# A change to a kernel

A Trainium2 kernel in raw Bass. Each change is traced through the code before it is run; then its result is given, and at the end why.

## The kernel

This version passes the check below.

~~~python
from contextlib import ExitStack
from itertools import accumulate
import concourse.bass as bass
from concourse import mybir
B, F, D = 2048, 26, 128
H1, H2 = 512, 256
NPAIR = F * (F - 1) // 2
ONE_HOT = (1, 3, 4, 5, 6, 10, 12, 14)
ROWS = 1000
GATHERED = tuple(f for f in range(F) if f not in ONE_HOT)
NO, NG = len(ONE_HOT), len(GATHERED)
COLUMNS = GATHERED + ONE_HOT
CH = 256
NCH = B // CH
TILES = CH // 128
GROUPS = CH // 4
FW = F + 1
KT = 8
KP = ROWS // KT
SPLIT = KP // 16 * 16
PW = 32 + FW
TILE_W = 128 // 2 * PW
ET_TILES = 3
PHASE = [(step[0], int(step[1:])) for step in (
    "T0 G4 O4 G5 T1 O5 G6 T2 O6 G7 T3 A0 A1 O7 T4 A2 A3 T5 Z0 Z1 Z2 G0 "
    "T6 L0 G1 T7 G2 L1 G3 T8 O0 L2 T9 O1 T10 O2 L3 T11 O3").split()]
def later(kind, n):
    if kind == "O" and n < UNITS // 2:
        return 1
    return -1 if kind in "AZL" or kind == "G" and n >= G_STEPS // 2 else 0
TR_TABLES = 3
TR_HALF = NG // TR_TABLES
TR_SLOTS = TILES * TR_HALF
PAIRS = NO // 2
UNITS = NO
G_STEPS = 8
G_GROUPS = GROUPS // G_STEPS
ID_RING = 2
OH_RING = KT
ROW_RING = 8
STAGES = 4
LANDED = 16 * TR_TABLES
A_BANKS = -(-F // 8)
PLAN = [(kind, p + later(kind, n), n) for p in range(-1, NCH + 1) for kind, n in PHASE
        if 0 <= p + later(kind, n) < NCH]
STARTED = [x for x in PLAN if x[0] == "T" or x[0] == "O" and x[2] % 2 == 0]
EMPTIED = {(kind, c, n - n % 2 if kind == "O" else n): i for i, (kind, c, n) in enumerate(
    x for x in PLAN if x[0] == "T" or x[0] == "O" and x[2] % 2 == 1)}
SLOT = {x: i for i, x in enumerate(STARTED)}
PACKS = [(i // 8, (i, i + 2), i // 4 * 4 + 1 + i % 2) for i in range(F - 2) if i % 4 < 2] + \
    [(A_BANKS - 1, (i,), i + 1) for i in (F - 2, F - 1)]
PACK_AT = list(accumulate([len(cols) * (FW - f) for _, cols, f in PACKS], initial=0))
KZ = -(-PACK_AT[-1] // 128)
ZW = KZ * 128
A_USES = A_BANKS + KZ
M_USES = 4
W_LOADS = 16 * (KZ + 6)
W_READY = 3 + 2 * (1 + KZ)
def z_inputs():
    rows = []
    for _, cols, f in PACKS:
        for i in cols:
            for j in range(f, FW):
                if j == F:
                    rows.append(D + COLUMNS[i])
                elif j > i:
                    a, b = sorted((COLUMNS[i], COLUMNS[j]))
                    rows.append(D + F + a * (F - 1) - a * (a - 1) // 2 + b - a - 1)
                else:
                    rows.append(-1)
    return rows + [-1] * (ZW - len(rows))
def wait(eng, sem, value):
    if value > 0:
        eng.wait_ge(sem, value)
def dlrm_tower(nc, dense_t, ids_gather, ids_one_hot, tables, w1_dense, w1_z, b1, w2, b2, w3, out):
    f32, f32r, i32 = mybir.dt.float32, mybir.dt.float32r, mybir.dt.int32
    ALU, ACT = mybir.AluOpType, mybir.ActivationFunctionType
    ctx = ExitStack()
    with ctx:
        def sb(name, shape, dt=f32):
            return ctx.enter_context(nc.sbuf_tensor(name, shape, dt))
        def banks(name, n):
            return [ctx.enter_context(nc.psum_tensor(f"{name}{i}", [128, 512], f32)) for i in range(n)]
        def sem(name):
            return ctx.enter_context(nc.semaphore(name))
        ident = sb("ident", [128, 128])
        first_row = sb("first_row", [128, 1])
        table_hi = sb("table_hi", [128, NO, KT, D], f32r)
        table_lo = sb("table_lo", [128, NO, KT, D], f32r)
        idx = sb("idx", [128, NCH * TILES * NG], i32)
        rows = sb("rows", [128, ROW_RING, TR_TABLES, D])
        idb = sb("idb", [128, ID_RING, 2, CH], i32)
        one_hot = sb("one_hot", [128, OH_RING, 2, CH], f32r)
        xt = [sb(f"xt{i}", [128, CH]) for i in range(2)]
        et = sb("et", [128, ET_TILES * TILE_W])
        gram = sb("gram", [128, GROUPS * F])
        spare = et[:, (ET_TILES - 1) * TILE_W:]
        staging = [spare[:, n * KT * D:(n + 1) * KT * D] for n in range(STAGES - 1)] + [gram[:, 0:KT * D]]
        table = [staging[n % STAGES].rearrange("p (k d) -> p k d", k=KT) for n in range(NO)]
        w2_raw = staging[0]
        w1_again = staging[1][:, 0:H1]
        z = sb("z", [128, 4, ZW])
        x_parts = [sb(f"x_{part}", [128, CH], f32r) for part in ("hi", "lo")]
        zt_parts = [sb(f"zt_{part}", [128, KZ, CH], f32r) for part in ("hi", "lo")]
        h1_parts = [sb(f"h1_{part}", [128, H1 // 128, CH], f32r) for part in ("hi", "lo")]
        h2 = sb("h2", [128, H2 // 128, CH])
        y = h2[0:1, 0, :]
        w1_parts = [sb(f"w1_{part}", [128, 1 + KZ, H1], f32r) for part in ("hi", "lo")]
        flat_z = z[:, :, :].rearrange("p a b -> p (a b)")
        w1_raw = [flat_z[:, i * H1:(i + 1) * H1] for i in range(KZ)] + [staging[1][:, H1:2 * H1]]
        w2_parts = [sb(f"w2_{part}", [128, H1 // 128, H2], f32r) for part in ("hi", "lo")]
        w3s = sb("w3s", [128, H2 // 128])
        b1s = sb("b1s", [128, H1 // 128])
        b2s = sb("b2s", [128, H2 // 128])
        et_ps = banks("et_ps", 2)
        g_ps = banks("g_ps", 2)
        a_ps = banks("a_ps", 2)
        m_ps = banks("m_ps", 2)
        idx_in = [sem(f"idx_in{i}") for i in range(2)]
        idb_in = [sem(f"idb_in{i}") for i in range(ID_RING)]
        table_in = [sem(f"table_in{n}") for n in range(NO)]
        xt_in = [sem(f"xt_in{i}") for i in range(2)]
        w_in = sem("w_in")
        consts = sem("consts")
        table_hi_done = sem("table_hi_done")
        table_lo_done = sem("table_lo_done")
        w_ready = sem("w_ready")
        z_cleared = sem("z_cleared")
        pads_cleared = sem("pads_cleared")
        rows_in = [sem(f"rows_in{j}") for j in range(ROW_RING)]
        oh_ready = sem("oh_ready")
        oh_used = sem("oh_used")
        t_done = sem("t_done")
        et_copied = sem("et_copied")
        xt_copied = sem("xt_copied")
        g_done = sem("g_done")
        g_copied = sem("g_copied")
        a_done = sem("a_done")
        a_free = sem("a_free")
        zt_hi_done = sem("zt_hi_done")
        x_hi_done = sem("x_hi_done")
        x_split = sem("x_split")
        m_done = sem("m_done")
        m_free = sem("m_free")
        h1_split = sem("h1_split")
        y_out = sem("y_out")
        waits_apart = sem("waits_apart")
        block = ctx.enter_context(nc.Block())
        def apart(eng):
            eng.sem_inc(waits_apart, 1)
        def et_ap(tile, at, dims):
            a = et[:, tile % ET_TILES * TILE_W + at:]
            return bass.AP(a.tensor, a.offset, [a.ap[0]] + dims)
        def et_fields(tile, f, n):
            return et_ap(tile, f, [[1, n], [PW, 64], [32, 2]])
        @block.sync
        def _(sp):
            def load_ids(pair):
                wait(sp, oh_ready, (pair - ID_RING + 1) * KT)
                c, i = divmod(pair, PAIRS)
                src = ids_one_hot[c:c + 1, 2 * i:2 * i + 2, :]
                sp.dma_start(idb[:, pair % ID_RING, :, :], src.broadcast_to([128, 2, CH]))\
                    .then_inc(idb_in[pair % ID_RING], 16)
            def load_dense(c):
                wait(sp, xt_copied, c - 1)
                wait(sp, x_split, c - 1)
                sp.dma_start(xt[c % 2][:, :], dense_t[:, c * CH:(c + 1) * CH]).then_inc(xt_in[c % 2], 16)
            first = TILES * NG
            sp.dma_start(idx[:, 0:first], ids_gather[:, 0:first]).then_inc(idx_in[0], 16)
            load_ids(0)
            for n, f in enumerate(ONE_HOT):
                if n >= STAGES:
                    sp.wait_ge(table_lo_done, n - STAGES + 1)
                src = tables[f].rearrange("(p k) d -> p k d", k=KT)
                sp.dma_start(table[n][0:SPLIT], src[0:SPLIT]).then_inc(table_in[n], 16)
                sp.dma_start(table[n][SPLIT:KP], src[SPLIT:KP]).then_inc(table_in[n], 16)
                if n == 1:
                    sp.dma_start(idx[:, first:], ids_gather[:, first:]).then_inc(idx_in[1], 16)
                    load_ids(1)
                if n == STAGES - 1:
                    load_dense(0)
                    load_dense(1)
                    for k in range(KZ):
                        src = w1_z[(k - 1) * 128:k * 128, :] if k else w1_dense[0:D, :]
                        sp.dma_start(w1_raw[k], src).then_inc(w_in, 16)
                    sp.dma_start(b1s[:, :], b1).then_inc(w_in, 16)
                    sp.dma_start(b2s[:, :], b2).then_inc(w_in, 16)
                    sp.dma_start(w3s[:, :], w3).then_inc(w_in, 16)
            load_ids(2)
            sp.wait_ge(table_lo_done, STAGES + 2)
            sp.dma_start(w1_again, w1_dense[D:, :]).then_inc(w_in, 16)
            sp.dma_start(w1_raw[KZ], w1_z[(KZ - 1) * 128:, :]).then_inc(w_in, 16)
            sp.dma_start(w2_raw.rearrange("p (k n) -> p k n", n=H2), w2.rearrange("(k p) n -> p k n", p=128))\
                .then_inc(w_in, 16)
            for pair in range(3, NCH * PAIRS):
                load_ids(pair)
                if pair % PAIRS == 0 and pair // PAIRS >= 2:
                    load_dense(pair // PAIRS)
        @block.gpsimd
        def _(pool):
            nc.gpsimd.memset(ident[:, :], 0.0).then_inc(consts, 1)
            nc.gpsimd.iota(first_row[:, :], [[0, 1]], base=0, channel_multiplier=KT,
                           allow_small_or_imprecise_dtypes=True).then_inc(consts, 1)
            pool.wait_ge(consts, 2)
            nc.gpsimd.affine_select(out=ident[:, :], in_=ident[:, :], compare_op=ALU.not_equal, fill=1.0,
                                    base=0, pattern=[[-1, 128]], channel_multiplier=1).then_inc(consts, 1)
            pool.wait_ge(idx_in[0], 16)
            for i in range(NCH * TR_SLOTS):
                if i == TR_SLOTS:
                    pool.wait_ge(idx_in[1], 16)
                wait(pool, t_done, i - ROW_RING + 1)
                apart(pool)
                tile, j = divmod(i, TR_HALF)
                for n in range(TR_TABLES):
                    k = j * TR_TABLES + n
                    nc.gpsimd.indirect_dma_start(
                        out=rows[:, i % ROW_RING, n, :], out_offset=None, in_=tables[GATHERED[k]],
                        in_offset=bass.IndirectOffsetOnAxis(idx[:, tile * NG + k:tile * NG + k + 1], 0))\
                        .then_inc(rows_in[i % ROW_RING], 16)
        @block.scalar
        def _(act):
            act.sem_inc(m_free, 2)
            def table_hi_part(n):
                act.wait_ge(table_in[n], 32)
                nc.scalar.copy(table_hi[0:KP, n], table[n][0:KP]).then_inc(table_hi_done, 1)
            for n in range(STAGES):
                table_hi_part(n)
            for kind, c, n in PLAN:
                if kind == "O" and n == 0:
                    wait(act, g_done, (c - 1) * G_STEPS + G_STEPS // 2)
                    if c == 1:
                        act.wait_ge(table_lo_done, NO)
                        act.wait_ge(w_ready, W_READY)
                    act.wait_ge(xt_in[c % 2], (c // 2 + 1) * 16)
                    for t in range(TILES):
                        src = xt[c % 2][:, t * 128:(t + 1) * 128].rearrange("d (u s) -> d u s", s=2)
                        last = nc.scalar.copy(et_ap(TILES * c + t, F, [[PW, 64], [32, 2]]), src)
                    last.then_inc(xt_copied, 1)
                if kind == "O" and n % 2 == 1:
                    act.wait_ge(oh_used, (c * PAIRS + n // 2 + 1) * KT)
                    src = et_ps[SLOT["O", c, n - 1] % 2][:, :].rearrange("d (f t u s) -> d t f u s", f=2, t=TILES, s=2)
                    for t in range(TILES):
                        last = nc.scalar.copy(et_fields(TILES * c + t, NG + n - 1, 2), src[:, t])
                    last.then_inc(et_copied, 1)
                    if c == 0 and STAGES + n < NO:
                        table_hi_part(STAGES + n - 1)
                        table_hi_part(STAGES + n)
                if kind == "T":
                    act.wait_ge(t_done, c * TR_SLOTS + n + 1)
                    src = et_ps[SLOT["T", c, n] % 2][:, 0:TR_TABLES * 128]
                    nc.scalar.copy(et_fields(TILES * c + n // TR_HALF, n % TR_HALF * TR_TABLES, TR_TABLES),
                                   src.rearrange("d (f u s) -> d f u s", f=TR_TABLES, s=2)).then_inc(et_copied, 1)
                if kind == "L" and n < 2:
                    if c == 0 and n == 0:
                        act.wait_ge(w_in, W_LOADS)
                    act.wait_ge(m_done, c * M_USES + n + 1)
                    wait(act, y_out, c * 16)
                    wait(act, h1_split, c * 2 + n)
                    for m in (2 * n, 2 * n + 1):
                        for dst in (h1_parts[0][:, m, :], h2[:, m % 2, :]):
                            last = nc.scalar.activation(dst, m_ps[n][:, m % 2 * CH:m % 2 * CH + CH], ACT.Relu,
                                                        bias=b1s[:, m:m + 1])
                    last.then_inc(m_free, 1)
                if kind == "Z":
                    act.wait_ge(a_done, c * A_USES + A_BANKS + n + 1)
                    src = a_ps[(c * A_USES + A_BANKS + n) % 2][:, 0:CH].rearrange("z (q g) -> z q g", q=4)
                    nc.scalar.copy(zt_parts[0][:, n, :].rearrange("z (g q) -> z q g", q=4), src)\
                        .then_inc(zt_hi_done, 1)
                if kind == "L" and n == 2:
                    act.wait_ge(m_done, c * M_USES + 3)
                    act.wait_ge(h1_split, c * 2 + 2)
                    for m in range(2):
                        last = nc.scalar.activation(h2[:, m, :], m_ps[0][:, m * CH:(m + 1) * CH], ACT.Relu,
                                                    bias=b2s[:, m:m + 1])
                    last.then_inc(m_free, 1)
                if kind == "L" and n == 3:
                    act.wait_ge(m_done, c * M_USES + 4)
                    nc.scalar.copy(y, m_ps[1][0:1, 0:CH]).then_inc(m_free, 1)
                    act.wait_ge(m_free, c * M_USES + 4 + 2)
                    act.dma_start(out[:, c * CH:(c + 1) * CH], y).then_inc(y_out, 16)
            act.wait_ge(y_out, NCH * 16)
        @block.vector
        def _(dve):
            dve.sem_inc(a_free, 2)
            def clear_pads(tile):
                nc.vector.memset(et_ap(tile, FW, [[PW, 64], [1, 32 - FW]]), 0.0).then_inc(pads_cleared, 1)
            for bank in g_ps:
                nc.vector.memset(bank[:, :], 0.0).then_inc(pads_cleared, 1)
            for tile in range(ET_TILES - 1):
                clear_pads(tile)
            def split_parts(parts, src, hi_done, count, done):
                hi, lo = parts
                nc.vector.tensor_copy(hi, src).then_inc(hi_done, 1)
                dve.wait_ge(hi_done, count)
                nc.vector.tensor_tensor(lo, src, hi.bitcast(f32), ALU.subtract).then_inc(done, 1)
            def table_lo_part(n):
                dve.wait_ge(table_hi_done, n + 1)
                nc.vector.tensor_tensor(table_lo[0:KP, n], table[n][0:KP], table_hi[0:KP, n].bitcast(f32),
                                        ALU.subtract).then_inc(table_lo_done, 1)
            def build(unit):
                pair, half = divmod(unit, 2)
                if half == 0:
                    dve.wait_ge(idb_in[pair % ID_RING], (pair // ID_RING + 1) * 16)
                for k in range(half * KT // 2, (half + 1) * KT // 2):
                    at = pair * KT + k
                    wait(dve, oh_used, at - OH_RING + 1)
                    nc.vector.tensor_scalar(one_hot[0:KP, at % OH_RING, :, :], idb[0:KP, pair % ID_RING, :, :],
                                            first_row[0:KP, 0:1], float(k), ALU.subtract, ALU.is_equal)\
                        .then_inc(oh_ready, 1)
                if half == 1 and pair + 1 < PAIRS:
                    table_lo_part(2 * pair + 2)
                    table_lo_part(2 * pair + 3)
            def split_weights():
                dve.wait_ge(w_in, W_LOADS)
                split_parts([t[:, :, :] for t in w2_parts], w2_raw.rearrange("p (k n) -> p k n", n=H2),
                            w_ready, 1, w_ready)
                nc.vector.tensor_tensor(w1_raw[0], w1_raw[0], w1_again, ALU.add).then_inc(w_ready, 1)
                dve.wait_ge(w_ready, 3)
                for k in range(1 + KZ):
                    split_parts([t[:, k, :] for t in w1_parts], w1_raw[k], w_ready, 2 * k + 4, w_ready)
                dve.wait_ge(w_ready, W_READY)
                nc.vector.memset(z[0:GROUPS, :, PACK_AT[-1]:ZW], 0.0).then_inc(z_cleared, 1)
                clear_pads(ET_TILES - 1)
            dve.wait_ge(consts, 3)
            table_lo_part(0)
            table_lo_part(1)
            build(0)
            for kind, c, n in PLAN:
                a_bank = a_ps[(c * A_USES + (A_BANKS if kind == "Z" else 0) + n) % 2]
                if kind == "O" and c * UNITS + n + 1 < NCH * UNITS:
                    build(c * UNITS + n + 1)
                if kind == "G":
                    dve.wait_ge(g_done, c * G_STEPS + n + 1)
                    dst = gram[:, :].rearrange("p (f g) -> p g f", f=F)[:, n * G_GROUPS:(n + 1) * G_GROUPS, :]
                    src = g_ps[n % 2][:, 0:G_GROUPS * 2 * F].rearrange("p (g s f) -> p g s f", s=2, f=F)
                    for q in range(4):
                        at = slice(32 * q, 32 * q + 32)
                        last = nc.vector.tensor_copy(dst[at], src[at, :, q % 2, :])
                    last.then_inc(g_copied, 1)
                    if c == 0 and n == G_STEPS // 2 - 1:
                        split_weights()
                    if n == G_STEPS // 2:
                        wait(dve, m_done, (c - 1) * M_USES + 2)
                        dve.wait_ge(xt_in[c % 2], (c // 2 + 1) * 16)
                        split_parts([t[:, :] for t in x_parts], xt[c % 2][:, :], x_hi_done, c + 1, x_split)
                if kind == "A":
                    dve.wait_ge(a_done, c * A_USES + n + 1)
                    for at, (bank, cols, f) in zip(PACK_AT, PACKS):
                        if bank == n:
                            half = cols[0] % 2 * GROUPS
                            i = cols[0] % 8 // 2
                            dst = z[0:GROUPS, :, at:at + len(cols) * (FW - f)]
                            src = a_bank[half:half + GROUPS, :].rearrange("g (i q f) -> g i q f", i=4, q=4)
                            last = nc.vector.tensor_copy(
                                dst.rearrange("g q (i f) -> g i q f", i=len(cols)),
                                src[:, i:i + len(cols), :, f:FW])
                    last.then_inc(a_free, 1)
                if kind == "Z":
                    dve.wait_ge(zt_hi_done, c * KZ + n + 1)
                    hi, lo = [t[:, n, :].rearrange("z (g q) -> z q g", q=4) for t in zt_parts]
                    nc.vector.tensor_tensor(lo, a_bank[:, 0:CH].rearrange("z (q g) -> z q g", q=4),
                                            hi.bitcast(f32), ALU.subtract).then_inc(a_free, 1)
                if kind == "L" and n < 2:
                    dve.wait_ge(m_free, c * M_USES + n + 1 + 2)
                    half = slice(2 * n, 2 * n + 2)
                    nc.vector.tensor_tensor(h1_parts[1][:, half, :], h2[:, :, :],
                                            h1_parts[0][:, half, :].bitcast(f32), ALU.subtract)\
                        .then_inc(h1_split, 1)
        @block.tensor
        def _(pe):
            pe.wait_ge(consts, 3)
            for kind, c, n in PLAN:
                if kind in "TO" and (kind == "T" or n % 2 == 0) and SLOT[kind, c, n] >= 2:
                    pe.wait_ge(et_copied, EMPTIED[STARTED[SLOT[kind, c, n] - 2]] + 1)
                if kind == "T":
                    i = c * TR_SLOTS + n
                    ps = et_ps[SLOT["T", c, n] % 2]
                    pe.wait_ge(rows_in[i % ROW_RING], (i // ROW_RING + 1) * LANDED)
                    for k in range(TR_TABLES):
                        last = nc.tensor.transpose(ps[:, k * 128:(k + 1) * 128], rows[:, i % ROW_RING, k, :], ident[:, :])
                    last.then_inc(t_done, 1)
                if kind == "O":
                    pair = c * PAIRS + n // 2
                    ps = et_ps[SLOT["O", c, n - n % 2] % 2]
                    for k in range(n % 2 * KT // 2, (n % 2 + 1) * KT // 2):
                        at = pair * KT + k
                        pe.wait_ge(oh_ready, at + 1)
                        for j in range(2):
                            for part in (table_hi, table_lo):
                                last = nc.tensor.matmul(ps[:, j * CH:(j + 1) * CH], part[0:KP, n // 2 * 2 + j, k, :],
                                                        one_hot[0:KP, at % OH_RING, j, :],
                                                        start=k == j == 0 and part is table_hi,
                                                        stop=k == KT - 1 and j == 1 and part is table_lo)
                        last.then_inc(oh_used, 1)
                if kind == "G":
                    if c == 0 and n == 0:
                        pe.wait_ge(pads_cleared, 2 + ET_TILES - 1)
                    if c == 1 and n == 0:
                        pe.wait_ge(pads_cleared, 2 + ET_TILES)
                    if n % (G_STEPS // 2) == 0:
                        slot = (n // (G_STEPS // 2) + 1) * TR_HALF - 1
                        pe.wait_ge(et_copied, max(EMPTIED["T", c, slot], EMPTIED["O", c, NO - 2]) + 1)
                        pe.wait_ge(xt_copied, c + 1)
                    wait(pe, g_copied, c * G_STEPS + n - 1)
                    tile = TILES * c + n // (G_STEPS // 2)
                    for grp in range(G_GROUPS):
                        for t in range(2):
                            at = ((n % (G_STEPS // 2) * G_GROUPS + grp) * 2 + t) * PW
                            last = nc.tensor.matmul(
                                g_ps[n % 2][64 * t:64 * t + PW, grp * 2 * F:(grp + 1) * 2 * F],
                                et_ap(tile, at, [[1, PW]]), et_ap(tile, at, [[32, 2], [1, F]]), start=True, stop=True)
                    last.then_inc(g_done, 1)
                if kind == "A":
                    if n == 0:
                        pe.wait_ge(g_copied, (c + 1) * G_STEPS)
                    pe.wait_ge(a_free, c * A_USES + n + 1)
                    a_bank = a_ps[(c * A_USES + n) % 2]
                    apart(pe)
                    for i in range(8 * n, min(8 * n + 8, F), 2):
                        last = nc.tensor.transpose(a_bank[:, i % 8 * 64:i % 8 * 64 + 128],
                                                   gram[:, i * GROUPS:(i + 2) * GROUPS], ident[:, :])
                    last.then_inc(a_done, 1)
                if kind == "Z":
                    pe.wait_ge(z_cleared, 1)
                    pe.wait_ge(a_free, c * A_USES + A_BANKS + max(n + 1, 2))
                    apart(pe)
                    a_bank = a_ps[(c * A_USES + A_BANKS + n) % 2]
                    for q in range(4):
                        last = nc.tensor.transpose(a_bank[:, q * GROUPS:(q + 1) * GROUPS],
                                                   z[0:GROUPS, q, n * 128:(n + 1) * 128],
                                                   ident[0:GROUPS, 0:GROUPS])
                    last.then_inc(a_done, 1)
                if kind == "L" and n < 2:
                    if c == 0 and n == 0:
                        pe.wait_ge(w_ready, W_READY)
                    pe.wait_ge(m_free, c * M_USES + n + 1)
                    pe.wait_ge(x_split, c + 1)
                    for m in (2 * n, 2 * n + 1):
                        dst = m_ps[n][:, m % 2 * CH:m % 2 * CH + CH]
                        for k in range(1 + KZ):
                            if m == 0 and k > 0:
                                pe.wait_ge(a_free, c * A_USES + A_BANKS + k + 2)
                            for a, b in ((0, 0), (1, 0), (0, 1)):
                                rhs = zt_parts[b][:, k - 1, :] if k else x_parts[b][:, :]
                                last = nc.tensor.matmul(dst, w1_parts[a][:, k, m * 128:(m + 1) * 128],
                                                        rhs, start=k == 0 and (a, b) == (0, 0),
                                                        stop=k == KZ and (a, b) == (0, 1))
                    last.then_inc(m_done, 1)
                if kind == "L" and n == 2:
                    pe.wait_ge(m_free, c * M_USES + 2 + 1)
                    for m in range(2):
                        for k in range(4):
                            if m == 0 and k % 2 == 0:
                                pe.wait_ge(h1_split, c * 2 + k // 2 + 1)
                            for a, b in ((0, 0), (1, 0), (0, 1)):
                                last = nc.tensor.matmul(m_ps[0][:, m * CH:(m + 1) * CH],
                                                        w2_parts[a][:, k, m * 128:(m + 1) * 128],
                                                        h1_parts[b][:, k, :],
                                                        start=k == 0 and (a, b) == (0, 0),
                                                        stop=k == 3 and (a, b) == (0, 1))
                    last.then_inc(m_done, 1)
                if kind == "L" and n == 3:
                    pe.wait_ge(m_free, c * M_USES + 3 + 2)
                    for k in range(H2 // 128):
                        last = nc.tensor.matmul(m_ps[1][0:1, 0:CH], w3s[:, k:k + 1], h2[:, k, :],
                                                start=k == 0, stop=k == H2 // 128 - 1)
                    last.then_inc(m_done, 1)
def kernel(**inputs):
    import numpy as np
    import concourse.bacc as bacc
    from concourse.bass_utils import run_bass_kernel_spmd
    nc = bacc.Bacc("TRN2", target_bir_lowering=False, num_devices=1)
    arrays = {}
    def give(name, a):
        a = np.ascontiguousarray(a)
        arrays[name] = a
        return nc.dram_tensor(name, a.shape, mybir.dt.from_np(a.dtype), kind="ExternalInput").ap()
    ids = np.asarray(inputs["ids"])
    gather = ids[:, list(GATHERED)].reshape(NCH * TILES, 128, NG).transpose(1, 0, 2).reshape(128, NCH * TILES * NG)
    one_hot = ids[:, list(ONE_HOT)].reshape(NCH, CH, NO).transpose(0, 2, 1)
    w1 = np.asarray(inputs["W_top1"])
    z_rows = np.array(z_inputs())
    w1_z = np.zeros((ZW, H1), w1.dtype)
    w1_z[z_rows >= 0] = w1[z_rows[z_rows >= 0]]
    args = [
        give("dense_t", np.asarray(inputs["r_dense_features"]).T),
        give("ids_gather", gather),
        give("ids_one_hot", one_hot),
        [give(f"tbl_{f}_in", np.asarray(inputs[f"tbl_{f}"])) for f in range(F)],
        give("w1_dense", np.concatenate([w1[:D], w1[D + F + NPAIR:]])),
        give("w1_z", w1_z),
        give("b1", np.asarray(inputs["b_top1"]).reshape(H1 // 128, 128).T),
        give("w2", np.asarray(inputs["W_top2"])),
        give("b2", np.asarray(inputs["b_top2"]).reshape(H2 // 128, 128).T),
        give("w3", np.asarray(inputs["W_top3"]).reshape(H2 // 128, 128).T),
    ]
    out = nc.dram_tensor("out", (1, B), mybir.dt.float32, kind="ExternalOutput").ap()
    dlrm_tower(nc, *args, out)
    r = run_bass_kernel_spmd(nc, [arrays], core_ids=[0])
    return r.results[0]["out"].reshape(B, 1)
~~~

## The check

Each version is built for the chip and then run in the instruction-level simulator with its race detector on. The run must end, and the outputs must be finite and agree with the reference within bounds. A version can fail by a data race, a semaphore race, a deadlock, NaN or inf, wrong values, a read of memory that it has not written, or a refusal by the build. The simulator fills memory that was never written with NaN and refuses most reads of bytes that still belong to an earlier tile.

## Change 1, to the kernel above

~~~diff
--- before.py
+++ after.py
@@ -5,7 +5,7 @@
 B, F, D = 2048, 26, 128
 H1, H2 = 512, 256
 NPAIR = F * (F - 1) // 2
-ONE_HOT = (1, 3, 4, 5, 6, 10, 12, 14)
+ONE_HOT = (1, 3, 4, 5, 6, 10, 12, 14, 16, 17)
 ROWS = 1000
 GATHERED = tuple(f for f in range(F) if f not in ONE_HOT)
 NO, NG = len(ONE_HOT), len(GATHERED)
@@ -18,26 +18,26 @@
 KT = 8
 KP = ROWS // KT
 SPLIT = KP // 16 * 16
-PW = 32 + FW
-TILE_W = 128 // 2 * PW
+TILE_W = 128 * FW
 ET_TILES = 3
 PHASE = [(step[0], int(step[1:])) for step in (
-    "T0 G4 O4 G5 T1 O5 G6 T2 O6 G7 T3 A0 A1 O7 T4 A2 A3 T5 Z0 Z1 Z2 G0 "
-    "T6 L0 G1 T7 G2 L1 G3 T8 O0 L2 T9 O1 T10 O2 L3 T11 O3").split()]
+    "T0 O5 G4 G5 T1 O6 G6 G7 O7 T2 A0 A1 T3 O8 A2 A3 O9 Z0 Z1 "
+    "T4 Z2 G0 G1 G2 G3 L0 O0 T5 O1 L1 T6 O2 T7 L2 O3 L3 O4").split()]
 def later(kind, n):
-    if kind == "O" and n < UNITS // 2:
+    if kind == "O" and n < AHEAD:
         return 1
     return -1 if kind in "AZL" or kind == "G" and n >= G_STEPS // 2 else 0
-TR_TABLES = 3
+AHEAD = 5
+TR_TABLES = 4
 TR_HALF = NG // TR_TABLES
 TR_SLOTS = TILES * TR_HALF
 PAIRS = NO // 2
-UNITS = NO
 G_STEPS = 8
-G_GROUPS = GROUPS // G_STEPS
+G_BANKS = 4
+G_GROUPS = GROUPS // G_BANKS
 ID_RING = 2
-OH_RING = KT
-ROW_RING = 8
+OH_RING = 12
+ROW_RING = 6
 STAGES = 4
 LANDED = 16 * TR_TABLES
 A_BANKS = -(-F // 8)
@@ -90,15 +90,16 @@
         idx = sb("idx", [128, NCH * TILES * NG], i32)
         rows = sb("rows", [128, ROW_RING, TR_TABLES, D])
         idb = sb("idb", [128, ID_RING, 2, CH], i32)
-        one_hot = sb("one_hot", [128, OH_RING, 2, CH], f32r)
+        one_hot = sb("one_hot", [128, OH_RING, CH], f32r)
         xt = [sb(f"xt{i}", [128, CH]) for i in range(2)]
         et = sb("et", [128, ET_TILES * TILE_W])
         gram = sb("gram", [128, GROUPS * F])
         spare = et[:, (ET_TILES - 1) * TILE_W:]
         staging = [spare[:, n * KT * D:(n + 1) * KT * D] for n in range(STAGES - 1)] + [gram[:, 0:KT * D]]
         table = [staging[n % STAGES].rearrange("p (k d) -> p k d", k=KT) for n in range(NO)]
-        w2_raw = staging[0]
-        w1_again = staging[1][:, 0:H1]
+        w2_raw = staging[(NO - 4) % STAGES]
+        w1_late = staging[(NO - 2) % STAGES]
+        w1_again = w1_late[:, 0:H1]
         z = sb("z", [128, 4, ZW])
         x_parts = [sb(f"x_{part}", [128, CH], f32r) for part in ("hi", "lo")]
         zt_parts = [sb(f"zt_{part}", [128, KZ, CH], f32r) for part in ("hi", "lo")]
@@ -107,7 +108,7 @@
         y = h2[0:1, 0, :]
         w1_parts = [sb(f"w1_{part}", [128, 1 + KZ, H1], f32r) for part in ("hi", "lo")]
         flat_z = z[:, :, :].rearrange("p a b -> p (a b)")
-        w1_raw = [flat_z[:, i * H1:(i + 1) * H1] for i in range(KZ)] + [staging[1][:, H1:2 * H1]]
+        w1_raw = [flat_z[:, i * H1:(i + 1) * H1] for i in range(KZ)] + [w1_late[:, H1:2 * H1]]
         w2_parts = [sb(f"w2_{part}", [128, H1 // 128, H2], f32r) for part in ("hi", "lo")]
         w3s = sb("w3s", [128, H2 // 128])
         b1s = sb("b1s", [128, H1 // 128])
@@ -126,7 +127,7 @@
         table_lo_done = sem("table_lo_done")
         w_ready = sem("w_ready")
         z_cleared = sem("z_cleared")
-        pads_cleared = sem("pads_cleared")
+        g_cleared = sem("g_cleared")
         rows_in = [sem(f"rows_in{j}") for j in range(ROW_RING)]
         oh_ready = sem("oh_ready")
         oh_used = sem("oh_used")
@@ -148,15 +149,14 @@
         block = ctx.enter_context(nc.Block())
         def apart(eng):
             eng.sem_inc(waits_apart, 1)
-        def et_ap(tile, at, dims):
-            a = et[:, tile % ET_TILES * TILE_W + at:]
-            return bass.AP(a.tensor, a.offset, [a.ap[0]] + dims)
+        def et_tile(tile):
+            return et[:, tile % ET_TILES * TILE_W:(tile % ET_TILES + 1) * TILE_W]
         def et_fields(tile, f, n):
-            return et_ap(tile, f, [[1, n], [PW, 64], [32, 2]])
+            return et_tile(tile).rearrange("d (b f) -> d f b", f=FW)[:, f:f + n, :]
         @block.sync
         def _(sp):
             def load_ids(pair):
-                wait(sp, oh_ready, (pair - ID_RING + 1) * KT)
+                wait(sp, oh_ready, (pair - ID_RING + 1) * 2 * KT)
                 c, i = divmod(pair, PAIRS)
                 src = ids_one_hot[c:c + 1, 2 * i:2 * i + 2, :]
                 sp.dma_start(idb[:, pair % ID_RING, :, :], src.broadcast_to([128, 2, CH]))\
@@ -171,6 +171,8 @@
             for n, f in enumerate(ONE_HOT):
                 if n >= STAGES:
                     sp.wait_ge(table_lo_done, n - STAGES + 1)
+                if n in (6, 8):
+                    load_ids(n // 2 - 1)
                 src = tables[f].rearrange("(p k) d -> p k d", k=KT)
                 sp.dma_start(table[n][0:SPLIT], src[0:SPLIT]).then_inc(table_in[n], 16)
                 sp.dma_start(table[n][SPLIT:KP], src[SPLIT:KP]).then_inc(table_in[n], 16)
@@ -186,13 +188,13 @@
                     sp.dma_start(b1s[:, :], b1).then_inc(w_in, 16)
                     sp.dma_start(b2s[:, :], b2).then_inc(w_in, 16)
                     sp.dma_start(w3s[:, :], w3).then_inc(w_in, 16)
-            load_ids(2)
-            sp.wait_ge(table_lo_done, STAGES + 2)
+            sp.wait_ge(table_lo_done, NO - 3)
+            sp.dma_start(w2_raw.rearrange("p (k n) -> p k n", n=H2), w2.rearrange("(k p) n -> p k n", p=128))\
+                .then_inc(w_in, 16)
+            sp.wait_ge(table_lo_done, NO - 1)
             sp.dma_start(w1_again, w1_dense[D:, :]).then_inc(w_in, 16)
             sp.dma_start(w1_raw[KZ], w1_z[(KZ - 1) * 128:, :]).then_inc(w_in, 16)
-            sp.dma_start(w2_raw.rearrange("p (k n) -> p k n", n=H2), w2.rearrange("(k p) n -> p k n", p=128))\
-                .then_inc(w_in, 16)
-            for pair in range(3, NCH * PAIRS):
+            for pair in range(4, NCH * PAIRS):
                 load_ids(pair)
                 if pair % PAIRS == 0 and pair // PAIRS >= 2:
                     load_dense(pair // PAIRS)
@@ -227,29 +229,36 @@
                 table_hi_part(n)
             for kind, c, n in PLAN:
                 if kind == "O" and n == 0:
-                    wait(act, g_done, (c - 1) * G_STEPS + G_STEPS // 2)
+                    wait(act, g_done, (c - 1) * G_BANKS + G_BANKS // 2)
                     if c == 1:
                         act.wait_ge(table_lo_done, NO)
                         act.wait_ge(w_ready, W_READY)
                     act.wait_ge(xt_in[c % 2], (c // 2 + 1) * 16)
                     for t in range(TILES):
-                        src = xt[c % 2][:, t * 128:(t + 1) * 128].rearrange("d (u s) -> d u s", s=2)
-                        last = nc.scalar.copy(et_ap(TILES * c + t, F, [[PW, 64], [32, 2]]), src)
+                        last = nc.scalar.copy(et_fields(TILES * c + t, F, 1)[:, 0, :],
+                                              xt[c % 2][:, t * 128:(t + 1) * 128])
                     last.then_inc(xt_copied, 1)
                 if kind == "O" and n % 2 == 1:
-                    act.wait_ge(oh_used, (c * PAIRS + n // 2 + 1) * KT)
-                    src = et_ps[SLOT["O", c, n - 1] % 2][:, :].rearrange("d (f t u s) -> d t f u s", f=2, t=TILES, s=2)
+                    act.wait_ge(oh_used, (c * NO + n + 1) * KT)
+                    src = et_ps[SLOT["O", c, n - 1] % 2][:, :].rearrange("d (f t b) -> d t f b", f=2, t=TILES)
                     for t in range(TILES):
                         last = nc.scalar.copy(et_fields(TILES * c + t, NG + n - 1, 2), src[:, t])
                     last.then_inc(et_copied, 1)
-                    if c == 0 and STAGES + n < NO:
-                        table_hi_part(STAGES + n - 1)
-                        table_hi_part(STAGES + n)
+                if kind == "O" and c == 0 and n + STAGES < NO:
+                    table_hi_part(n + STAGES)
+                if kind == "G" and n % 2 == 1:
+                    bank = n // 2
+                    act.wait_ge(g_done, c * G_BANKS + bank + 1)
+                    if c == 0 and n == 1:
+                        act.wait_ge(table_lo_done, NO)
+                    dst = gram[:, :].rearrange("p (f g) -> p g f", f=F)[:, bank * G_GROUPS:(bank + 1) * G_GROUPS, :]
+                    src = g_ps[bank % 2][:, 0:G_GROUPS * F].rearrange("p (g f) -> p g f", f=F)
+                    nc.scalar.copy(dst, src).then_inc(g_copied, 1)
                 if kind == "T":
                     act.wait_ge(t_done, c * TR_SLOTS + n + 1)
                     src = et_ps[SLOT["T", c, n] % 2][:, 0:TR_TABLES * 128]
                     nc.scalar.copy(et_fields(TILES * c + n // TR_HALF, n % TR_HALF * TR_TABLES, TR_TABLES),
-                                   src.rearrange("d (f u s) -> d f u s", f=TR_TABLES, s=2)).then_inc(et_copied, 1)
+                                   src.rearrange("d (f b) -> d f b", f=TR_TABLES)).then_inc(et_copied, 1)
                 if kind == "L" and n < 2:
                     if c == 0 and n == 0:
                         act.wait_ge(w_in, W_LOADS)
@@ -282,12 +291,8 @@
         @block.vector
         def _(dve):
             dve.sem_inc(a_free, 2)
-            def clear_pads(tile):
-                nc.vector.memset(et_ap(tile, FW, [[PW, 64], [1, 32 - FW]]), 0.0).then_inc(pads_cleared, 1)
             for bank in g_ps:
-                nc.vector.memset(bank[:, :], 0.0).then_inc(pads_cleared, 1)
-            for tile in range(ET_TILES - 1):
-                clear_pads(tile)
+                nc.vector.memset(bank[:, 0:G_GROUPS * F], 0.0).then_inc(g_cleared, 1)
             def split_parts(parts, src, hi_done, count, done):
                 hi, lo = parts
                 nc.vector.tensor_copy(hi, src).then_inc(hi_done, 1)
@@ -301,15 +306,14 @@
                 pair, half = divmod(unit, 2)
                 if half == 0:
                     dve.wait_ge(idb_in[pair % ID_RING], (pair // ID_RING + 1) * 16)
-                for k in range(half * KT // 2, (half + 1) * KT // 2):
-                    at = pair * KT + k
+                for k in range(KT):
+                    at = unit * KT + k
                     wait(dve, oh_used, at - OH_RING + 1)
-                    nc.vector.tensor_scalar(one_hot[0:KP, at % OH_RING, :, :], idb[0:KP, pair % ID_RING, :, :],
+                    nc.vector.tensor_scalar(one_hot[0:KP, at % OH_RING, :], idb[0:KP, pair % ID_RING, half, :],
                                             first_row[0:KP, 0:1], float(k), ALU.subtract, ALU.is_equal)\
                         .then_inc(oh_ready, 1)
-                if half == 1 and pair + 1 < PAIRS:
-                    table_lo_part(2 * pair + 2)
-                    table_lo_part(2 * pair + 3)
+                if unit + 1 < NO:
+                    table_lo_part(unit + 1)
             def split_weights():
                 dve.wait_ge(w_in, W_LOADS)
                 split_parts([t[:, :, :] for t in w2_parts], w2_raw.rearrange("p (k n) -> p k n", n=H2),
@@ -320,29 +324,19 @@
                     split_parts([t[:, k, :] for t in w1_parts], w1_raw[k], w_ready, 2 * k + 4, w_ready)
                 dve.wait_ge(w_ready, W_READY)
                 nc.vector.memset(z[0:GROUPS, :, PACK_AT[-1]:ZW], 0.0).then_inc(z_cleared, 1)
-                clear_pads(ET_TILES - 1)
             dve.wait_ge(consts, 3)
             table_lo_part(0)
-            table_lo_part(1)
             build(0)
             for kind, c, n in PLAN:
                 a_bank = a_ps[(c * A_USES + (A_BANKS if kind == "Z" else 0) + n) % 2]
-                if kind == "O" and c * UNITS + n + 1 < NCH * UNITS:
-                    build(c * UNITS + n + 1)
-                if kind == "G":
-                    dve.wait_ge(g_done, c * G_STEPS + n + 1)
-                    dst = gram[:, :].rearrange("p (f g) -> p g f", f=F)[:, n * G_GROUPS:(n + 1) * G_GROUPS, :]
-                    src = g_ps[n % 2][:, 0:G_GROUPS * 2 * F].rearrange("p (g s f) -> p g s f", s=2, f=F)
-                    for q in range(4):
-                        at = slice(32 * q, 32 * q + 32)
-                        last = nc.vector.tensor_copy(dst[at], src[at, :, q % 2, :])
-                    last.then_inc(g_copied, 1)
-                    if c == 0 and n == G_STEPS // 2 - 1:
-                        split_weights()
-                    if n == G_STEPS // 2:
-                        wait(dve, m_done, (c - 1) * M_USES + 2)
-                        dve.wait_ge(xt_in[c % 2], (c // 2 + 1) * 16)
-                        split_parts([t[:, :] for t in x_parts], xt[c % 2][:, :], x_hi_done, c + 1, x_split)
+                if kind == "O" and c * NO + n + 1 < NCH * NO:
+                    build(c * NO + n + 1)
+                if kind == "G" and c == 0 and n == G_STEPS // 2 - 1:
+                    split_weights()
+                if kind == "G" and n == G_STEPS // 2:
+                    wait(dve, m_done, (c - 1) * M_USES + 2)
+                    dve.wait_ge(xt_in[c % 2], (c // 2 + 1) * 16)
+                    split_parts([t[:, :] for t in x_parts], xt[c % 2][:, :], x_hi_done, c + 1, x_split)
                 if kind == "A":
                     dve.wait_ge(a_done, c * A_USES + n + 1)
                     for at, (bank, cols, f) in zip(PACK_AT, PACKS):
@@ -380,39 +374,37 @@
                         last = nc.tensor.transpose(ps[:, k * 128:(k + 1) * 128], rows[:, i % ROW_RING, k, :], ident[:, :])
                     last.then_inc(t_done, 1)
                 if kind == "O":
-                    pair = c * PAIRS + n // 2
                     ps = et_ps[SLOT["O", c, n - n % 2] % 2]
-                    for k in range(n % 2 * KT // 2, (n % 2 + 1) * KT // 2):
-                        at = pair * KT + k
+                    for k in range(KT):
+                        at = (c * NO + n) * KT + k
                         pe.wait_ge(oh_ready, at + 1)
-                        for j in range(2):
-                            for part in (table_hi, table_lo):
-                                last = nc.tensor.matmul(ps[:, j * CH:(j + 1) * CH], part[0:KP, n // 2 * 2 + j, k, :],
-                                                        one_hot[0:KP, at % OH_RING, j, :],
-                                                        start=k == j == 0 and part is table_hi,
-                                                        stop=k == KT - 1 and j == 1 and part is table_lo)
+                        for part in (table_hi, table_lo):
+                            last = nc.tensor.matmul(ps[:, n % 2 * CH:(n % 2 + 1) * CH], part[0:KP, n, k, :],
+                                                    one_hot[0:KP, at % OH_RING, :], start=k == 0 and part is table_hi,
+                                                    stop=k == KT - 1 and part is table_lo)
                         last.then_inc(oh_used, 1)
                 if kind == "G":
+                    bank = n // 2
                     if c == 0 and n == 0:
-                        pe.wait_ge(pads_cleared, 2 + ET_TILES - 1)
-                    if c == 1 and n == 0:
-                        pe.wait_ge(pads_cleared, 2 + ET_TILES)
+                        pe.wait_ge(g_cleared, 2)
                     if n % (G_STEPS // 2) == 0:
                         slot = (n // (G_STEPS // 2) + 1) * TR_HALF - 1
                         pe.wait_ge(et_copied, max(EMPTIED["T", c, slot], EMPTIED["O", c, NO - 2]) + 1)
                         pe.wait_ge(xt_copied, c + 1)
-                    wait(pe, g_copied, c * G_STEPS + n - 1)
-                    tile = TILES * c + n // (G_STEPS // 2)
-                    for grp in range(G_GROUPS):
-                        for t in range(2):
-                            at = ((n % (G_STEPS // 2) * G_GROUPS + grp) * 2 + t) * PW
-                            last = nc.tensor.matmul(
-                                g_ps[n % 2][64 * t:64 * t + PW, grp * 2 * F:(grp + 1) * 2 * F],
-                                et_ap(tile, at, [[1, PW]]), et_ap(tile, at, [[32, 2], [1, F]]), start=True, stop=True)
-                    last.then_inc(g_done, 1)
+                    if n % 2 == 0:
+                        wait(pe, g_copied, c * G_BANKS + bank - 1)
+                    e = et_tile(TILES * c + n // (G_STEPS // 2))
+                    for i in range(GROUPS // G_STEPS):
+                        grp = n * GROUPS // G_STEPS + i
+                        for q in range(4):
+                            at, col = (4 * grp + q) % 128 * FW, grp % G_GROUPS * F
+                            last = nc.tensor.matmul(g_ps[bank % 2][32 * q:32 * q + FW, col:col + F], e[:, at:at + FW],
+                                                    e[:, at:at + F], start=True, stop=True)
+                    if n % 2 == 1:
+                        last.then_inc(g_done, 1)
                 if kind == "A":
                     if n == 0:
-                        pe.wait_ge(g_copied, (c + 1) * G_STEPS)
+                        pe.wait_ge(g_copied, (c + 1) * G_BANKS)
                     pe.wait_ge(a_free, c * A_USES + n + 1)
                     a_bank = a_ps[(c * A_USES + n) % 2]
                     apart(pe)
~~~

### Trace

1. Hunks, in order.
 - Constants: `ONE_HOT` gains tables 16 and 17 (NO=10, NG=16). `TILE_W = 128 * FW` = 3456. New `PHASE`, `AHEAD = 5`, `TR_TABLES = 4`, `G_BANKS = 4`, `OH_RING = 12`, `ROW_RING = 6`.
 - Buffers: `one_hot` is [128,12,256]. `w2_raw` and `w1_late` become computed stages. `pads_cleared` becomes `g_cleared`.
 - `et` is addressed as sample × 27.
 - SP: `load_ids` thresholds of 16 per pair, loads inside the table loop, later weight loads reordered.
 - ACT: new `et` views, one `table_hi_part` per unit, and the copy out of `g_ps`.
 - DVE: pad clearing and the Gram copy go, one unit builds 8 one-hots.
 - PE: one table per unit; four 27-row Gram matmuls per group.

2. Derived numbers. TR_HALF=4, TR_SLOTS=8, PAIRS=5, and T0..T7 are all in `PHASE`. G_GROUPS=16, so a Gram bank holds 16*26=416 columns of 512. The packs sum to 375 columns, so KZ=3 and ZW=384, as before. Fields are 16 gathered, 10 one-hot and dense at 26, which fills FW=27.

3. SBUF bytes per partition. The tables take 81920, `et` 41472, `w1_parts` 16384, `rows` 12288, `one_hot` 12288, `h1_parts` 8192, `w2_parts` 8192, `gram` 6656. `z` and `zt_parts` take 6144 each and `idb` 4096. `xt`, `x_parts` and `h2` take 2048 each. `idx` takes 1024, `ident` 512 and the small ones 36. The sum is 211492. The Trainium skill (SBUF page) gives 224 KiB less 16 KiB of scratch, 212992 bytes. About 1500 bytes remain, and padding four tiny tensors to 32 bytes adds under 100. It fits.

4. Does the staging fit? `spare` is 3456 floats and three stages take 3072. Stage 2 is used by tables 2 and 6, and `w2_raw = staging[(NO - 4) % STAGES]` is stage 2, loaded after `table_lo_done` ≥ 7, that is after table 6. `w1_late` is stage 0, last used by table 8 and loaded after ≥ 9. The increments come from one in-order DVE queue. `W_LOADS`=144 equals 6+3 loads of 16. No overwrite.

5. Is there a start-up cycle? DVE does lo(0), `build(0)` with lo(1), then at plan O n it does `build(n+1)` with lo(n+2). ACT does hi(0..3), then hi(n+4) at O n. lo(n+2) needs hi(n+2), from ACT's O n-2. hi(n+4) needs table n+4, whose load waits for lo(n), done at O n-2.
 SP at n=6 waits for lo(2), then `oh_ready` ≥ 16, both from `build(1)`. At n=8 it waits for lo(4) and 32, both by `build(3)`. Pair 2 serves `build(4)` at O3 and pair 3 serves `build(6)` at O5. Pair 4 is loaded after ≥ 9, lo(8) in `build(7)`, and is first needed by `build(8)` at O7. Each dependency goes to earlier plan work, so nothing closes a circle.

6. Can PE read a table half before it is written? PE waits only on `oh_ready`. lo(n) stands before unit n's one-hots on DVE, and lo(n) waited on hi(n). `oh_ready` for unit n therefore implies both.

7. `one_hot` ring: `at` reuses the slot of `at-12`, and the wait is `oh_used` ≥ `at-11`, exactly one past it. `build(n+1)` ends needing 8n+4 uses, midway through O n on PE, which needs only `build(n)`. No lock. `idb` pair p waits 16(p-1), both units of pair p-2.

8. `et_ps` slots with the new `PHASE`. Starts per phase: T0 T1 O6 T2 T3 O8 T4 O0' T5 T6 O2' T7 O4'. A start waits for the emptying of the slot two before it. T6 waits for O0', emptied at O1, which precedes T6. O4' waits for O2', emptied at O3, just before. T1 of the next phase waits for O4', emptied at O5, before T1. At most one start lies between an even O and its odd partner, so no bank is demanded while half filled. ACT increments `et_copied` in the plan order that `EMPTIED` counts.

9. Accumulation in that shared bank: the odd unit's `start=k == 0` clears the whole bank's bits. The Trainium skill (PSUM page) says bits only, not data, and two open groups are the danger. The even unit has issued all 16 matmuls by then, so its half keeps its sums.

10. Gathers: `i` maps to tile i//4 and tables 4j..4j+3; PE transposes four into 512 columns, one bank. The ring of 6 waits `t_done` ≥ i-5, and `LANDED` is 64 for four DMAs. The indices agree on Pool, PE and ACT.

11. Gram addressing. Step n handles groups 8n..8n+7; `at` is (4*grp+q)%128*27. n=0 starts at sample 0; n=3 ends at group 31, sample 127; n=4 restarts at 0 in the second tile. The output is partitions 32q..32q+26, starts 0, 32, 64, 96, which the Trainium skill (TensorE page) allows as column tiles. Rows 27..31 of each quadrant keep the memset zeros over `0:G_GROUPS*F`, the very columns ACT copies. `g_cleared` ≥ 2 orders that memset. Layout in `gram` is still row 32q+f, column f*64+g, as A expects.

12. Does ACT read a Gram bank while PE writes it? Use u=4c+bank; PE at even n waits `g_copied` ≥ u-1, so use u-2 is out. ACT at odd n waits `g_done` ≥ u+1, incremented only at odd n by the last matmul. Both other banks are free of the pair.

13. Who protects `gram` from ACT's new write? Table 7 staged there: `table_lo_done` ≥ NO at the first copy, with lo(9) at O7, before G1. Later, A of chunk c-1 must have read it: ACT's Z0 of c-1 waits a later `a_done` count before G0 of chunk c in the plan. Ordered.

14. Reuse of `et` slots: chunk c's tile 2c+1 replaces tile 2(c-1), read by G0..G3 of c-1. ACT at O0 waits `g_done` ≥ (c-1)*4+2, exactly those banks; tile 2c replaces 2c-3, finished earlier. Chunk 1 also waits `w_ready` before writing the staging tile. All 27 fields are written before G: `et_copied` covers slot 3 or 7 and O9, and `xt_copied` the dense one.

15. DVE lost its `g_done` waits. The x split keeps its own `m_done` and `xt_in` waits; A waits `a_done`, which follows `g_copied` ≥ 4(c+1). The A, Z, L order in `PHASE` is unchanged, and L0 still follows Z2.

16. Tables 16 and 17 are reshaped by `"(p k) d -> p k d"` and cut at 125 rows; their row count is set in the inputs, left out here. Nothing printed contradicts 1000.

17. Weighing: no fault survived. The riskiest new access is ACT's write of `gram`, closed by `act.wait_ge(table_lo_done, NO)` at first and by ACT's Z wait on `a_done` afterwards. Residual doubt lies in the tight SBUF total and the unseen table sizes. The forecast is a pass.

Verdict before the run: it passes the check (chance of passing: 84 in 100).

### Result

The version passed the check. It also gave the right result on a Trainium2 chip.

## Why change 1 passed

A near version failed with a data race:

~~~text
RaceCondition: Single-core race (core 0)
WRITE(et) without proper synchronization with prior op READ(et) which is Activation instruction #19, but this WRITE is only synchronized with Activation instructions through #14. The current op is SDMA packets on HWDGE queue of SP (qSPDynamicHW) engines 0,1,2,3,4,5,6,7,8,9,10,11,12,13,14,15 (#34 on engine 0).
Prior Instruction I-1124 : ACT TensorCopy wait:S[table_in9]>=32 out=[dt.float32r@table_hi_set+9216:[[10240, 125], [1, 1024]]] in=[dt.float32@et_set+7936:[[10368, 125], [1, 1024]]]  update:S[table_hi_done]++1
[cut]
~~~

From that version to this one:

~~~diff
--- before.py
+++ after.py
@@ -98,6 +98,7 @@
         staging = [spare[:, n * KT * D:(n + 1) * KT * D] for n in range(STAGES - 1)] + [gram[:, 0:KT * D]]
         table = [staging[n % STAGES].rearrange("p (k d) -> p k d", k=KT) for n in range(NO)]
-        w2_raw = staging[0]
-        w1_again = staging[1][:, 0:H1]
+        w2_raw = staging[(NO - 4) % STAGES]
+        w1_late = staging[(NO - 2) % STAGES]
+        w1_again = w1_late[:, 0:H1]
         z = sb("z", [128, 4, ZW])
         x_parts = [sb(f"x_{part}", [128, CH], f32r) for part in ("hi", "lo")]
@@ -108,5 +109,5 @@
         w1_parts = [sb(f"w1_{part}", [128, 1 + KZ, H1], f32r) for part in ("hi", "lo")]
         flat_z = z[:, :, :].rearrange("p a b -> p (a b)")
-        w1_raw = [flat_z[:, i * H1:(i + 1) * H1] for i in range(KZ)] + [staging[1][:, H1:2 * H1]]
+        w1_raw = [flat_z[:, i * H1:(i + 1) * H1] for i in range(KZ)] + [w1_late[:, H1:2 * H1]]
         w2_parts = [sb(f"w2_{part}", [128, H1 // 128, H2], f32r) for part in ("hi", "lo")]
         w3s = sb("w3s", [128, H2 // 128])
@@ -188,9 +189,10 @@
                     sp.dma_start(b2s[:, :], b2).then_inc(w_in, 16)
                     sp.dma_start(w3s[:, :], w3).then_inc(w_in, 16)
-            sp.wait_ge(table_lo_done, NO - 2)
+            sp.wait_ge(table_lo_done, NO - 3)
+            sp.dma_start(w2_raw.rearrange("p (k n) -> p k n", n=H2), w2.rearrange("(k p) n -> p k n", p=128))\
+                .then_inc(w_in, 16)
+            sp.wait_ge(table_lo_done, NO - 1)
             sp.dma_start(w1_again, w1_dense[D:, :]).then_inc(w_in, 16)
             sp.dma_start(w1_raw[KZ], w1_z[(KZ - 1) * 128:, :]).then_inc(w_in, 16)
-            sp.dma_start(w2_raw.rearrange("p (k n) -> p k n", n=H2), w2.rearrange("(k p) n -> p k n", p=128))\
-                .then_inc(w_in, 16)
             for pair in range(4, NCH * PAIRS):
                 load_ids(pair)
~~~

The easiest place to break was the reuse of `et` as staging. With NO=10, table n sits in `staging[n % STAGES]`: table 6 in stage 2, 7 in `gram`, 8 in stage 0, 9 in stage 1.

The near version kept `w2_raw = staging[0]` and `w1_again = staging[1][:, 0:H1]`, now the places of tables 8 and 9, behind `sp.wait_ge(table_lo_done, NO - 2)`. Eight increments prove only tables 0 to 7. The message names ACT's copy waiting on `table_in9`, reading `et_set+7936`: 2*3456+1024, stage 1. The overwriting DMA is likely `w1_again` or `w1_raw[KZ]`, which share that stage; the message does not say which.

Here `w2_raw = staging[(NO - 4) % STAGES]` is stage 2, loaded after `sp.wait_ge(table_lo_done, NO - 3)` = 7, so after table 6. `w1_late` is stage 0, loaded after `NO - 1` = 9, so after table 8. Table 9's stage gets no weights. ACT's reads are covered too, because each subtraction first does `dve.wait_ge(table_hi_done, n + 1)`.

The rule comes from the code and the message: a DMA may overwrite a stage only once it is ordered after the reads of the table then in it, here by a count of `table_lo_done` that includes that table.

The trace in hindsight. The forecast was right. Step 4 decided it: stage 2 after 7, stage 0 after 9. It left ACT's reads unmentioned there; step 6's "lo(n) waited on hi(n)" supplies them. Step 17 ranked `gram` as riskiest, though the near run broke in the staging.

Two false details. Step 11, "row 32q+f, column f*64+g": the two fields differ; rows run over 27 fields, columns over 26. Step 12, "Both other banks are free": `banks("g_ps", 2)` leaves one other bank.

The byte sum of 211492, the 375 packed columns and the slot order recount correctly. Step 16 rested on table row counts left out of the listing. The pass settles that doubt and the space doubt.

To carry over. When a change alters how many tables rotate through staging, recompute which table last occupies each stage that weights reuse. Then check that the wait before each weight load counts that table.
